# Conditional RMSNorm gated-GELU feed-forward with quantised down projection and residual

A Trainium2 kernel in Tile, and a series of changes to it. Each change is traced through the code, then its result is given.

The kernel normalises each token row, scales it by a conditioning vector, and forms the gated up projection from F16 high and low parts, with seven products from batch 1 on; the results wait in the 18 slots of `H`. While batch `b` is projected, the hidden values of batch `b - 1` are rounded to integers, piece by piece, into `q_view(b - 1)`, which lies over the half of `R` that held that batch's turned inputs. `Pair` objects then multiply those integers by ternary weights, with sums of blocks in place of some products, and the residual is added on the way out. PE does the products, DVE and ACT share evacuation and rounding, POOL takes element-wise sums and the maxima across partitions, and SP issues most of the loads and stores. The `Filler` queues decide at build time where each piece falls in the text, and accesses to the same bytes are ordered as the text has them.

## The inputs

The reference program's inputs, by name, type and shape:

~~~text
x: float32 [4, 1024, 512]
cond_256: float32 [4, 128]
L0_cond_norm_w: float32 [512, 128]
L0_cond_up_w: float32 [4096, 512]
L0_cond_down_w: float32 [512, 2048]
~~~

## The kernel

This version passes the check below. Parts that the changes do not touch are left out, as marked.

~~~python
from contextlib import ExitStack
import concourse.bass as bass
import concourse.tile as tile
from concourse import bass_isa, mybir
from concourse.masks import make_identity
from concourse._compat import with_exitstack
F32 = mybir.dt.float32
F16 = mybir.dt.float16
BF16 = mybir.dt.bfloat16
F8 = mybir.dt.float8e4
I32 = mybir.dt.int32
AF = mybir.ActivationFunctionType
ALU = mybir.AluOpType
AX = mybir.AxisListType
PSUM = bass.MemoryType.PSUM
P = 128
EXPONENT = 0x7F800000
MAGIC = 1.5 * 2.0**23
EPS = 1e-6
W_UP = 2.0**12
X_UP = 2.0**8
C_ALL = 7
SX = {0: 0, 1: 1, 4: 2, 5: 3, 6: 4}
SY = {3: 0, 2: 1}
W_AT = {
# ... lines 26 to 38 left out
):
    nc = tc.nc
    PE, ACT, DVE, POOL, SP = nc.tensor, nc.scalar, nc.vector, nc.gpsimd, nc.sync
    B, S, D = x.shape
    C = cond.shape[1]
    FF = down_w.shape[1]
    TOK = 512
    HALF = D // 2
    NA = TOK // P
    NK = D // P
    NJ = FF // P
# ... lines 50 to 52 left out
    cpool = ctx.enter_context(tc.tile_pool(name="const", bufs=1))
    sm = ctx.enter_context(tc.tile_pool(name="small", bufs=2))
    wpool = ctx.enter_context(tc.tile_pool(name="work", bufs=2))
    psum = ctx.enter_context(tc.tile_pool(name="psum", bufs=2, space=PSUM))
    ident = cpool.tile([P, P], F32, name="ident")
    neghalf = cpool.tile([P, 4], F32, name="neghalf")
    DVE.memset(neghalf, -0.5)
    one = cpool.tile([P, 1], F32, name="one")
    DVE.memset(one, 1.0)
    ones = one.to_broadcast([P, P])
    R = cpool.tile([P, 2, NA * 2048], F32, name="R")
    M_AT = NA * C_ALL * HALF
    NSLOT = NJ + 2
    H = cpool.tile([P, NSLOT, 2, TOK], F32, name="H")
    wd = cpool.tile([P, 2, 4, NJ // 2, P], BF16, name="wd")
    wd8 = wd.bitcast(F8).rearrange("p c k j (o y) -> p c k j o y", y=2)
    SXY = cpool.tile([P, 2, 7, 2, HALF], F16, name="SXY")
# ... lines 70 to 83 left out
    def t_view(b):
        v = R[:, b % 2].bitcast(F16)[:, : NA * C_ALL * 2 * HALF]
        return v.rearrange("p (a c l k t) -> p a c l k t", a=NA, c=C_ALL, l=2, k=2)
    def q_view(b):
        v = R[:, b % 2].bitcast(BF16)
        return v.rearrange("p (a h j t) -> p a h j t", a=NA, h=2, j=NJ)
    def m_view(b, h):
        return R[:, b % 2, M_AT + TOK * h : M_AT + TOK * (h + 1)]
    XP = R[:, 0, 0:4096].bitcast(F16)
    XP = XP.rearrange("p (l k t) -> p l k t", l=2, k=NK)
# ... lines 94 to 97 left out
    def s_tile(g):
        if g >= NJ:
            return SXY[:, (g + 1) % 2]
        return S_more if g % 3 == 2 else SXY[:, g % 3]
    def h_slots(g, n=1):
        s = g % NSLOT
        return H[:, s : s + n]
    def pow2_floor(t):
        ti = t.bitcast(I32)
        DVE.tensor_scalar(ti, ti, EXPONENT, None, ALU.bitwise_and)
    def bank(tag, bufs, shape=None, name=None):
        return psum.tile(shape or [P, TOK], F32, name=name or tag, tag=tag, bufs=bufs)
    def po_bank(name, shape=None):
        return bank("po", 3, shape, name)
    scT = cpool.tile([P, NK, B], F32, name="scT")
    dx = cpool.tile([P, B], F32, name="dx")
    ux = cpool.tile([P, B], F32, name="ux")
# ... lines 115 to 119 left out
    def cond_load_rest():
        v = cond[1:].rearrange("b c -> (b c)").partition_broadcast(P)
        ACT.dma_start(out=cb[:, 1:].rearrange("p b c -> p (b c)"), in_=v)
    def cond_first_row():
        pc = bank("B", 1, name="pc")
        PE.matmul(pc[:, :C], ones[:1, :], cn, start=True, stop=True)
        return pc
    def cond_scale(b, rows):
        for k in range(NK):
            DVE.scalar_tensor_tensor(
                dots, nw[:, k], 1.0, rows[:, :C], ALU.mult, ALU.mult, accum_out=scT[:, k, b : b + 1]
            )
# ... lines 132 to 139 left out
    def cond_largest(b0, b1):
        v = scT[:, :, b0:b1]
        DVE.tensor_scalar(v, v, 1.0, None, ALU.add)
        mx = sm.tile([P, B], F32, name=f"mx_{b0}", tag="mx")[:, : b1 - b0]
# ... lines 144 to 147 left out
    def cond_over(mx, b0, b1, tag):
        pm = bank(tag, {"po": 3}.get(tag, 2), [B, P], f"pm_{b0}")[: b1 - b0]
        PE.transpose(pm, mx, ident)
        return pm
    def cond_range(pm, b0, b1):
        n = b1 - b0
        d4 = sm.tile([B, 1], F32, name=f"d4_{b0}", tag="d4")[:n]
# ... lines 155 to 157 left out
        dg = sm.tile([B, B], F32, name=f"dg_{b0}", tag="dg")[:n, :n]
        DVE.tensor_scalar(dg, ident[:n, :n], d4, 1.0 / X_UP, ALU.mult, ALU.mult)
        return dg
    def cond_spread(dg, b0, b1, tag):
        n = b1 - b0
        pd = bank(tag, {"po": 3}.get(tag, 2), [P, B], f"pd_{b0}")[:, :n]
        PE.matmul(pd, ones[:n, :], dg, start=True, stop=True)
        return pd
    def cond_undo(pd, b0, b1):
        DVE.reciprocal(ux[:, b0:b1], pd)
        if b0 == 0:
            DVE.tensor_scalar(scT[:, :, 0], scT[:, :, 0], ux[:, 0:1], None, ALU.mult)
        DVE.tensor_copy(dx[:, b0:b1], pd)
    def cond_rows():
        for b in range(1, B):
            SP.dma_start(out=rows_dram[b].rearrange("(k p) -> p k", p=P), in_=scT[:, :, b])
    def cond_load_scale(b):
        sc = wpool.tile([P, D], F32, name=f"sc_{b}", tag="sc", bufs=1)
        SP.dma_start(out=sc, in_=rows_dram[b].partition_broadcast(P))
        return sc
    def cond_bring(b, sc):
        DVE.tensor_scalar(sc, sc, ux[:, b : b + 1], None, ALU.mult)
    sw = cpool.tile([P, NJ, 2], F32, name="sw")
    sg0 = sm.tile([P, NJ, 2], F32, name="sg_0", tag="sg")
    up_v = up_w.rearrange("(t j p) d -> j p t d", t=2, p=P)
    W_SLOT = {1: 12, 2: 13, 0: 14}
    iv = {}
    pw = {}
    def wn(j):
        return H[:, W_SLOT[j % 3]]
    def wf(j):
        return H[:, 11 if j == 2 else 15 + j % 2].rearrange("p t (n f) -> p (t n) f", n=2)
    sf = H[:, 17].rearrange("p t (n f) -> p (t n) f", n=2)
    def w_load(j, ts=(1, 0)):
        for t in ts:
            SP.dma_start(out=wn(j)[:, t], in_=up_v[j][:, t])
    def w_largest(j, t0=0, t1=2):
        t = slice(t0, t1)
        am = sm.tile([P, 2], F32, name=f"wam_{j}_{t0}", tag="wam")[:, t]
        DVE.tensor_reduce(am, wn(j)[:, t], AX.X, ALU.max, apply_absolute_value=True)
        return am
    def w_factor(j, am, t0=0, t1=2):
        t = slice(t0, t1)
        pow2_floor(am)
        DVE.tensor_scalar(sw[:, j, t], am, 2.0**-100, 1.0 / W_UP, ALU.max, ALU.mult)
        if j not in iv:
            iv[j] = sm.tile([P, 2], F32, name=f"iv_{j}", tag="iv", bufs=3)
        DVE.reciprocal(iv[j][:, t], sw[:, j, t])
    def w_range(j, t0=0, t1=2):
        w_factor(j, w_largest(j, t0, t1), t0, t1)
    def w_gain(j):
        DVE.tensor_scalar(sg0[:, j, :], sw[:, j, :], dx[:, 0:1], None, ALU.mult)
    def w_scale(j, ts=(1, 0), eng=POOL):
        for t in ts:
            w, r = wn(j)[:, t], iv[j][:, t : t + 1]
# ... lines 213 to 225 left out
    def a_parts(j):
        s = s_tile(j)
        return s[:, 0:2], A21[:, j % 3], s[:, 5]
# ... lines 229 to 244 left out
    def w_evac(j):
        for n in range(2):
            ACT.copy(wf(j)[:, 2 * n : 2 * n + 2].rearrange("p n f -> p (n f)"), pw[j][n])
    def s_sums(j):
        a11, a12, a21, a22 = (wf(j)[:, n] for n in range(4))
        POOL.tensor_tensor(sf[:, 0], a21, a22, ALU.add)
        POOL.tensor_tensor(sf[:, 2], a11, a21, ALU.subtract)
        POOL.tensor_tensor(sf[:, 1], sf[:, 0], a11, ALU.subtract)
        POOL.tensor_tensor(sf[:, 3], a12, sf[:, 1], ALU.subtract)
    def s_parts(j):
        s = s_tile(j)
        return (s[:, 2:5], sf[:, 0:3]), (s[:, 6:7], sf[:, 3:4])
    def s_high(j):
        for s, f in s_parts(j):
            ACT.copy(s[:, :, 0], f)
    def s_low(j, eng):
        for s, f in s_parts(j):
            eng.tensor_tensor(s[:, :, 1], f, s[:, :, 0], ALU.subtract)
    def s_spill(j):
        SP.dma_start(out=s_dram[j], in_=s_tile(j).rearrange("p c w f -> p (c w f)"))
    CUT = 5 * 2 * HALF
    def s_load_x(g):
        s = s_tile(g)[:, 0:5].rearrange("p c w f -> p (c w f)")
        SP.dma_start(out=s, in_=s_dram[g % NJ, :, :CUT])
    def s_load_y(g):
        s = s_tile(g)[:, 5:7].rearrange("p c w f -> p (c w f)")
        SP.dma_start(out=s, in_=s_dram[g % NJ, :, CUT:])
    wmean = cpool.tile([P, 1], F32, name="wmean")
    wsc = cpool.tile([P, 1], F32, name="wsc")
    wsum = cpool.tile([P, 2 * NK], F32, name="wsum")
    HF = FF // 2
    ND = 2 * NK
    def d_part(n):
        return R[:, 1, n * HF : (n + 1) * HF]
    def d_at(n):
        return n // 4 + 2 * (n % 2), n // 2 % 2, n % 2
    def d_load(n):
        c, u, _ = d_at(n)
        SP.dma_start(out=d_part(n), in_=down_w[c * P : (c + 1) * P, u * HF : (u + 1) * HF])
    def d_sum(n):
        jk = wpool.tile([P, HF], BF16, name=f"djk_{n}", tag="gm", bufs=1)
        ACT.activation(jk, d_part(n), AF.Abs, accum_out=wsum[:, n : n + 1])
    def d_total():
        part = sm.tile([P, 1], F32, name="wpart", bufs=1)
        DVE.tensor_reduce(part, wsum, AX.X, ALU.add)
        return part
    def d_mean(part):
        pm = po_bank("pmean", [P, 1])
        PE.matmul(pm, ones, part, start=True, stop=True)
        DVE.tensor_scalar(wmean, pm, 1.0 / (D * FF), 1e-5, ALU.mult, ALU.max)
        DVE.reciprocal(wsc, wmean)
    def d_round(n):
        dn = d_part(n)
        DVE.tensor_scalar(dn, dn, wsc, 1.0, ALU.mult, ALU.min)
        DVE.tensor_scalar(dn, dn, -1.0, MAGIC, ALU.max, ALU.add)
    tn = []
    def d_put(n):
        _, u, y = d_at(n)
        if y == 0:
            tn.append(wpool.tile([P, HF], BF16, name=f"tn_{n}", tag="v"))
# ... lines 305 to 308 left out
    def w_block(name):
        k, y = W_AT[name]
        return wd8[:, :, k, :, :, y]
    D_SUMS = [("T1", "B12", "B11"), ("T2", "B22", "T1"), ("T3", "B22", "B12"), ("T4", "B21", "T2")]
    def d_sums(n):
        o, m, l = (w_block(name) for name in D_SUMS[n])
        for c in range(2):
            POOL.tensor_tensor(o[:, c], m[:, c], l[:, c], ALU.subtract, saturate=False)
    def rsqrt(ssq, rs):
        DVE.tensor_scalar(ssq, ssq, 1.0 / D, EPS, ALU.mult, ALU.add)
        POOL.tensor_tensor(rs, ssq, neghalf[:, : rs.shape[-1]], ALU.pow)
    class Tokens:
        def __init__(self, b, a, at=None, nx_at=None):
            self.b, self.a = b, a
            if at is None:
                self.xn = wpool.tile([P, 2, D], F32, name=f"xn_{b}_{a}", tag="xn", bufs=1)
                self.xt = wpool.tile([P, 4, HALF], F32, name=f"xt_{b}_{a}", tag="xt", bufs=1)
            else:
                v = h_slots(at, 2)
                self.xn = v[:, 0]
                self.xt = v[:, 1].rearrange("p h (n d) -> p (h n) d", n=2)
            self.nx_at = nx_at
        def load(self):
            SP.dma_start(out=self.xn, in_=xv[self.b, self.a])
        def norm(self):
            b, a = self.b, self.a
            jk = self.xt.rearrange("p (h n) d -> p h (n d)", h=2)
            ssq = sm.tile([P, 2], F32, name=f"ssq_{b}_{a}", tag="ssq")
            self.rs = sm.tile([P, 2], F32, name=f"rs_{b}_{a}", tag="rs")
# ... lines 338 to 341 left out
            rsqrt(ssq, self.rs)
        def scale(self, sc):
            xn, xt = self.xn, self.xt
            for h in range(2):
# ... lines 346 to 351 left out
            if self.b > 1:
                self.sums()
        def sums(self):
            xn, xt = self.xn, self.xt
            b11, b21 = xn[:, 0, :HALF], xn[:, 0, HALF:]
            b12, b22 = xn[:, 1, :HALF], xn[:, 1, HALF:]
            POOL.tensor_tensor(xt[:, 3], b22, b12, ALU.subtract)
            POOL.tensor_tensor(xt[:, 1], b12, b11, ALU.subtract)
            POOL.tensor_tensor(xt[:, 2], xt[:, 3], b11, ALU.add)
            POOL.tensor_tensor(xt[:, 0], b21, xt[:, 2], ALU.subtract)
# ... lines 362 to 368 left out
        def high(self):
            if self.nx_at is None:
                self.nx = wpool.tile(
# ... lines 372 to 380 left out
        def low(self, eng):
            for n, f in self.parts():
                eng.tensor_tensor(n[:, :, 1], f, n[:, :, 0], ALU.subtract)
        def turn(self):
            SP.dma_start_transpose(
                t_view(self.b)[:, self.a].rearrange("p c l k t -> p (c l k) t"),
                self.nx.rearrange("p c l d -> p (c l d)"),
            )
    TERMS = [(w, 1 - w, k) for w in (1, 0) for k in range(2)] + [(0, 0, k) for k in range(2)]
    def product(c, g, ps, start, stop):
        s = s_tile(g)[:, SX[c] if c in SX else 5 + SY[c]]
        s = s.rearrange("p w (k f) -> p w k f", k=2)
        tv = t_view(g // NJ)
        o = ps.rearrange("p (a t) -> p a t", t=P)
        for n, (w, l, k) in enumerate(TERMS):
            PE.matmul(
                o, s[:, w, k, :], tv[:, :, c, l, k, :],
                start=start and n == 0, stop=stop and n == len(TERMS) - 1,
                skip_group_check=True,
            )
# ... lines 401 to 413 left out
    def gains(b):
        sg[b] = sm.tile([P, NJ, 2], F32, name=f"sg_{b}", tag="sg")
        DVE.tensor_scalar(sg[b], sw, dx[:, b : b + 1], None, ALU.mult)
    def gain(g, t):
        return sg[g // NJ][:, g % NJ, t : t + 1]
    def h_half(g, h):
        return h_slots(g)[:, 0, h]
    def nothing():
        pass
    def plain_half(j, h, between=nothing):
        pg = bank(*(("A", 2) if h or j == 1 else ("B", 1)), name=f"pg_{j}_{h}")
        plain(j, 1, h, pg)
        t1 = wpool.tile([P, TOK], F32, name=f"g_{j}_{h}", tag="t1")
# ... lines 427 to 431 left out
    def plain_first(between):
# ... lines 433 to 438 left out
        for n, (t, w, l, k) in enumerate(order):
            if n in between:
                between[n]()
            a = [gate[:, 0], gate[:, 1]] if t else [a21, a22]
            a = a[k // 2].rearrange("p w (k f) -> p w k f", k=2)
            PE.matmul(
                ps[t], a[:, w, k % 2, :], XP[:, l, k, :TOK],
                start=w + l + k == 0, stop=l == 1 and k == NK - 1,
            )
        t1 = wpool.tile([P, TOK], F32, name="g_0_0", tag="t1")
        ACT.activation(t1, ps[1], AF.Gelu, scale=gain(0, 1))
        DVE.scalar_tensor_tensor(h_half(0, 0), ps[0], gain(0, 0), t1, ALU.mult, ALU.mult)
    live = {}
    def slot(
        g, x=nothing, y=nothing, z=nothing, early=nothing, mid=(nothing,) * 3, late=nothing
    ):
        up = g < B * NJ
        prev = live.pop(g - 1, None)
        def first_value():
            product(5, g, cur["A"], False, True)
            cur["t2"] = wpool.tile([P, TOK], F32, name=f"t2_{g}", tag="t2")
            ACT.copy(cur["t2"], cur["A"])
        early()
        if up:
            cur = live[g] = {}
            cur["A"] = bank("A", 2, name=f"A_{g}")
            product(0, g, cur["A"], True, True)
            pb = bank("B", 1, name=f"B_{g}")
            ACT.copy(pb, cur["A"])
            cur["E"] = bank("E", 2, name=f"E_{g}")
            product(4, g, cur["E"], True, True)
            cur["v"] = wpool.tile([P, TOK], F32, name=f"v_{g}", tag="v")
            ACT.copy(cur["v"], cur["E"])
            if not prev:
                first_value()
            product(1, g, pb, False, True)
            cur["t1"] = wpool.tile([P, TOK], F32, name=f"t1_{g}", tag="t1")
            ACT.activation(cur["t1"], pb, AF.Gelu, scale=gain(g, 1))
        if prev:
            product(3, g - 1, prev["A"], False, True)
            DVE.scalar_tensor_tensor(
                h_half(g - 1, 0), prev["A"], gain(g - 1, 0), prev["t1"], ALU.mult, ALU.mult
            )
        x()
        if up and prev:
            first_value()
        mid[0]()
        y()
        if prev:
            product(2, g - 1, prev["E"], False, True)
            DVE.tensor_tensor(prev["t2"], prev["E"], prev["t2"], ALU.add)
            ACT.activation(prev["t2"], prev["t2"], AF.Gelu, scale=gain(g - 1, 1))
        mid[1]()
        if up:
            product(6, g, cur["A"], False, True)
            DVE.tensor_tensor(cur["v"], cur["A"], cur["v"], ALU.add)
        mid[2]()
        if prev:
            DVE.scalar_tensor_tensor(
                h_half(g - 1, 1), prev["v"], gain(g - 1, 0), prev["t2"], ALU.mult, ALU.mult
            )
        late()
        z()
    def pair_max(b, i, h):
        v = h_slots(b * NJ + 2 * i, 2)[:, :, h].rearrange("p j t -> p t j")
        m = m_view(b, h)
        if i == 0:
            return [lambda: DVE.tensor_reduce(m, v, AX.X, ALU.max, apply_absolute_value=True)]
        gm = []
        def largest():
            gm.append(wpool.tile([P, TOK], F32, name=f"gm_{b}_{i}_{h}", tag="gm", bufs=1))
            DVE.tensor_reduce(gm[0], v, AX.X, ALU.max, apply_absolute_value=True)
        return [largest, lambda: DVE.tensor_tensor(m, m, gm[0], ALU.max)]
    ready = sm.tile([P, 1], F32, name="ready", bufs=1)
    DVE.memset(ready, 0.0)
    def get_ready():
        POOL.partition_all_reduce(ready, ready, P, bass_isa.ReduceOp.max)
    def am_tile(b):
        return wpool.tile([P, 2 * TOK], F32, name=f"am_{b}", tag="am", bufs=1)
    def token_max(b, h, am):
        c = slice(h * TOK, (h + 1) * TOK)
        POOL.partition_all_reduce(am[:, c], m_view(b, h), P, bass_isa.ReduceOp.max)
    def token_scale(h, am):
        c = slice(h * TOK, (h + 1) * TOK)
        yield 0.5, lambda: DVE.tensor_scalar(
            am[:, c], am[:, c], 1e-5, 1.0 / 127.0, ALU.max, ALU.mult
        )
        def part(n):
            c = slice(n * P, (n + 1) * P)
            return lambda: DVE.reciprocal(am[:, c], am[:, c])
        for n in range(h * NA, (h + 1) * NA):
            yield 0.9, part(n)
    def token_turn(b, am, h0=0, h1=2):
        c = slice(h0 * TOK, h1 * TOK)
        SP.dma_start(out=am_dram[b : b + 1, c], in_=am[0:1, c])
    def token_undo(b, dq, h0=0, h1=2):
        n = slice(h0 * NA, h1 * NA)
        v = am_dram[b : b + 1, h0 * TOK : h1 * TOK].rearrange("o (n p) -> p (o n)", p=P)
        SP.dma_start(out=dq[:, n], in_=v)
        def bring():
            DVE.reciprocal(dq[:, n], dq[:, n])
            DVE.tensor_scalar(dq[:, n], dq[:, n], wmean, None, ALU.mult)
        return bring
    def grid_of(b, i, h):
        return h_slots(b * NJ + 2 * i, 2)[:, :, h], q_view(b)[:, :, h, 2 * i : 2 * i + 2]
    def by_tile(v):
        return v.rearrange("p j (a t) -> p a j t", a=NA)
    def quant_scale(b, i, h, s):
        v, _ = grid_of(b, i, h)
        r = s[:, h * TOK : (h + 1) * TOK].rearrange("p (o t) -> p o t", o=1)
        DVE.tensor_tensor(v, v, r.to_broadcast([P, 2, TOK]), ALU.mult)
    def quant_round(b, i, h):
        v, q = grid_of(b, i, h)
        DVE.tensor_scalar(q, by_tile(v), MAGIC, MAGIC, ALU.add, ALU.subtract)
    def quant_up(b, i, h):
        v, _ = grid_of(b, i, h)
        ACT.activation(v, v, AF.Copy, bias=MAGIC)
    def quant_down(b, i, h):
        v, q = grid_of(b, i, h)
        ACT.activation(q, by_tile(v), AF.Copy, bias=-MAGIC)
    def rows_of(b, h, a):
        r = b * S + h * TOK + a * P
        return slice(r, r + P)
    def down_load(b, h, a):
        xr = wpool.tile([P, D], F32, name=f"xr_{b}_{h}_{a}", tag="xr")
        SP.dma_start(out=xr, in_=xf[rows_of(b, h, a), :])
        return xr
# ... lines 566 to 574 left out
            )
    def down_end(b, h, a, po, xr, dq, c=slice(None), eng=SP):
        n = h * NA + a
        DVE.scalar_tensor_tensor(xr, po, dq[:, n : n + 1], xr, ALU.mult, ALU.add)
        eng.dma_start(out=of[rows_of(b, h, a), c], in_=xr)
    class Pair:
        def __init__(self, b, a):
            self.b, self.a = b, a
            self.s = {}
        def part(self, h, u, dt=BF16):
            v = R[:, self.b % 2].bitcast(dt)
            v = v.rearrange("p (a h u n) -> p a h u n", a=NA, h=2, u=2)
            return v[:, self.a, h, u]
        def sum1(self, place):
            self.s[1] = place.bitcast(BF16)
            POOL.tensor_tensor(self.s[1], self.part(1, 0), self.part(1, 1), ALU.add)
        def sums(self, place2=None, place4=None):
            a11, a12, a21 = self.part(0, 0), self.part(0, 1), self.part(1, 0)
            self.s[2] = place2.bitcast(F16) if place2 is not None else self.part(0, 0, F16)
            self.s[4] = place4.bitcast(F16) if place4 is not None else self.part(0, 1, F16)
            POOL.tensor_tensor(a21, a11, a21, ALU.subtract)
            POOL.tensor_tensor(self.s[2], self.s[1], a11, ALU.subtract)
            POOL.tensor_tensor(self.s[4], a12, self.s[2], ALU.subtract)
            self.s[3] = a21
        def product(self, w, name, bank, half, start, stop):
            w = w.rearrange("p (j t) -> p j t", t=P)
            t = w_block(name)
            n = NJ // 2
            for j in range(n):
                m, po = t[:, :, j], bank[:, half * HALF : (half + 1) * HALF]
                po = po.rearrange("p (c o) -> p c o", c=2)
                if start and j == 0:
                    m = m.rearrange("p (y c) o -> p y c o", y=1).to_broadcast([P, 2, 2, P])
                    po = bank.rearrange("p (y c o) -> p y c o", y=2, c=2)
                PE.matmul(
                    po, w[:, j], m, start=start and j == 0, stop=stop and j == n - 1,
                    skip_group_check=True,
                )
        def first(self, banks):
            self.banks = k1, _, k3 = banks
            self.product(self.part(0, 0), "B11", k1, 1, True, True)
            ACT.copy(k1[:, :HALF], k1[:, HALF:])
            self.product(self.s[1], "T1", k3, 0, True, True)
            self.product(self.part(0, 1), "B21", k1, 0, False, True)
        def third(self, xrs, dq):
            k1, k2, k3 = self.banks
            self.xrs, self.dq = xrs, dq
            self.product(self.s[2], "T2", k1, 1, False, True)
            ACT.copy(k2[:, HALF:], k1[:, HALF:])
            for h in range(2):
                self.onto(h, k3[:, :HALF], slice(HALF, D))
        def fourth(self):
            k1, k2, _ = self.banks
            self.product(self.s[4], "B22", k1, 1, False, True)
            self.product(self.s[3], "T3", k2, 1, False, True)
            ACT.copy(k2[:, :HALF], k2[:, HALF:])
            self.end(0)
        def fifth(self):
            self.product(self.part(1, 1), "T4", self.banks[1], 0, False, True)
            self.end(1)
        def onto(self, h, v, c):
            n = h * NA + self.a
            xr = self.xrs[h][:, c]
            DVE.scalar_tensor_tensor(xr, v, self.dq[:, n : n + 1], xr, ALU.mult, ALU.add)
        def end(self, h):
            self.onto(h, self.banks[h], slice(None))
            SP.dma_start(out=of[rows_of(self.b, h, self.a), :], in_=self.xrs[h])
    ctx.enter_context(tc.manual_schedule())
    start_t = sm.tile([P, 1], F32, name="start_t", bufs=1)
    eps = sm.tile([P, 1], F32, name="eps", bufs=1)
# ... lines 645 to 649 left out
    def first_load(n, m=1):
        SP.dma_start(
            out=X0[:, n : n + m],
            in_=xf[n * P : (n + m) * P, :].rearrange("(s p) d -> p s d", p=P),
        )
    ssq0 = sm.tile([P, 8], F32, name="ssq0", bufs=1)
    rs0 = sm.tile([P, 8], F32, name="rs0", bufs=1)
    def first_sum(n, eng=ACT):
        v, j, a = X0[:, n], junk[:, n % 4], ssq0[:, n : n + 1]
        if eng is ACT:
            ACT.activation(j, v, AF.Square, accum_out=a)
        else:
            eng.scalar_tensor_tensor(j, v, 1.0, v, ALU.mult, ALU.mult, accum_out=a)
    def rsqrt_start(t, y):
        z = sm.tile([P, NA], F32, name="newton", bufs=1)
        ACT.activation(z, t, AF.Sqrt, scale=1.0 / D, bias=eps)
        DVE.tensor_scalar(t, t, 1.0 / D, EPS, ALU.mult, ALU.add)
        DVE.reciprocal(y, z)
        DVE.tensor_tensor(z, y, y, ALU.mult)
        DVE.scalar_tensor_tensor(z, z, -0.5, t, ALU.mult, ALU.mult)
        DVE.scalar_tensor_tensor(y, z, 1.5, y, ALU.add, ALU.mult)
    def first_scale(n, eng):
        r = rs0[:, n : n + 1]
        if eng is ACT:
            ACT.activation(X0[:, n], X0[:, n], AF.Copy, scale=r)
        else:
            eng.tensor_scalar(X0[:, n], X0[:, n], r, 1.0, ALU.mult, ALU.mult)
    def first_turn(n, pts):
        for k in range(NK):
            c = (n % NA) * P
            PE.transpose(pts[k][:, c : c + P], X0[:, n, k * P : (k + 1) * P], ident)
    def first_high(h, k, pt):
        c = slice(h * TOK, (h + 1) * TOK)
        ACT.activation(XP[:, 0, k, c], pt, AF.Copy, scale=scT[:, k, 0:1])
    def first_low(h, k, pt, eng=DVE):
        c = slice(h * TOK, (h + 1) * TOK)
        eng.scalar_tensor_tensor(
            XP[:, 1, k, c], pt, scT[:, k, 0:1], XP[:, 0, k, c], ALU.mult, ALU.subtract
        )
    def keep_warm(n):
        pz = bank("A", 2, name="pz")
        for i in range(n):
            PE.matmul(pz, warm[:, :P], warm, start=True, stop=True)
# ... lines 693 to 709 left out
    keep_warm(7)
    am = w_largest(0, 1, 2)
    rsqrt_start(ssq0[:, 0:NA], rs0[:, 0:NA])
    for n, eng in ((3, DVE), (0, ACT), (2, POOL), (1, ACT)):
        first_scale(n, eng)
    w_factor(0, am, 1, 2)
    w_scale(0, (1,))
    cond_undo(pd, 0, 1)
    ptx = [po_bank(f"ptx_0_{k}") for k in range(3)] + [bank("A", 2, name="ptx_0_3")]
    for n in (3, 0, 2, 1):
        first_turn(n, ptx)
    w_turn(0, [bank("E", 2, name=f"pw_0_{t}") for t in (1, 0)], (1,))
    first_high(0, 0, ptx[0])
    w_high(0, (1,))
# ... lines 724 to 743 left out
    D_LOAD = {0: (4, 5), 1: (6, 7), 2: (0, 1), 3: (2, 3)}
    D_SUM = {1: (4, 5), 2: (6, 7), 3: (0, 1), 4: (2, 3)}
    D_ROUND = {5 + n: n for n in range(ND)}
    TOKENS = {6: 0, 8: 1, 10: 2, 12: 3}
    PAIRS = {
# ... lines 749 to 752 left out
    def first_batch(j, sc):
# ... lines 754 to 762 left out
        t = toks.get(j)
        odd = t is not None and j not in TOKENS
        if j + 1 < NJ:
            s_sums(j + 1)
        if odd:
            t.sums()
        if j + 3 < NJ:
            w_range(j + 3)
            w_gain(j + 3)
            w_scale(j + 3)
        if j == 5:
            part = d_total()
        plain_half(j, 0)
        if j == 3:
            pd = cond_spread(dg, 1, B, "po")
            cond_undo(pd, 1, B)
            cond_rows()
        pairs = PAIRS.get(j, ())
        for i, h in pairs[:2]:
            for f in pair_max(0, i, h):
                f()
        if j + 1 < NJ:
            s_high(j + 1)
            s_low(j + 1, POOL)
            s_spill(j + 1)
        if j + 2 < NJ:
# ... lines 789 to 793 left out
        if j == 5:
            d_mean(part)
        for i, h in pairs[2:]:
            for f in pair_max(0, i, h):
                f()
        if t and not odd:
            t.norm()
        if t and not odd:
            t.scale(sc)
        for n in D_SUM.get(j, ()):
            d_sum(n)
# ... lines 805 to 831 left out
    def other_half():
        ptx = [po_bank(f"ptx_1_{k}") for k in range(3)] + [bank("A", 2, name="ptx_1_3")]
        for n in range(NA, 2 * NA):
            first_turn(n, ptx)
        for k in range(NK):
            first_high(1, k, ptx[k])
            first_low(1, k, ptx[k])
    def s_all(j):
        s_high(j)
        s_low(j, POOL)
        s_spill(j)
    plain_first({6: second_part, 16: second_slot})
# ... lines 844 to 888 left out
    w_turn(4)
    w_high(4)
    w_evac(4)
    w_low(4)
    plain_half(2, 1)
    s_all(3)
    for n in D_SUM[2]:
        d_sum(n)
    for j in range(3, NJ):
        if j == 5:
            sc = cond_load_scale(1)
        if j == 6:
            cond_bring(1, sc)
        first_batch(j, sc if j >= 5 else None)
    PIECES = [
        (0, 0), (0, 1), (1, 0), (1, 1), (2, 0), (3, 0), (4, 0), (5, 0), (6, 0), (2, 1), (7, 0),
        (3, 1), (4, 1), (5, 1), (6, 1), (7, 1),
    ]
    BY_VECTOR = {(0, 0), (0, 1), (1, 0), (4, 0), (6, 0), (7, 0), (7, 1)}
    DOWN = {10: 0, 11: 1, 12: 2, 13: 3}
    SLOT_US = 9.07
    PAIR_US = 6.05 - 1.0
    OWN_US = 3.0
    class Filler:
        def __init__(self):
            self.items = []
        def add(self, slot, cost, f, due=None):
            self.items.append((slot, cost, f, due))
        def run(self, now, budget):
            n = 0
            while n < len(self.items):
                slot, cost, f, due = self.items[n]
                assert due is None or now <= due, (now, due)
                if slot > now or (cost > budget and due != now):
                    n += 1
                    if slot <= now:
                        break
                    continue
                del self.items[n]
                budget -= cost
                f(now)
            return budget
    AFTER = {"x": "y", "y": "z"}
    def after(now, n=1):
        j, p = now
        for _ in range(n):
            j, p = (j, AFTER[p]) if p in AFTER else (j + 1, "x")
        return j, p
    def add_pair(dve, act, b, i, h, at, then=None):
        steps = pair_max(b, i, h)
        for n, f in enumerate(steps):
            def go(now, f=f, last=n == len(steps) - 1):
                f()
                if last and then:
                    then(now)
            dve.add(at, 1.25 if n == 0 else 0.72, go)
    def add_pieces(dve, act, b, s, pieces, at):
        for i, h in pieces:
            slot = min(2 * i + 2, min(DOWN) - 1)
            def go(now, i=i, h=h, slot=slot):
                quant_scale(b, i, h, s)
                if (i, h) in BY_VECTOR:
                    quant_round(b, i, h)
                else:
                    act.add(after(now), 1.05, lambda now: quant_up(b, i, h), (slot, "y"))
                    act.add(after(now), 1.05, lambda now: quant_down(b, i, h), (slot, "y"))
            cost = 1.29 + (0.8 if (i, h) in BY_VECTOR else 0)
            dve.add(at, cost, go, (slot, "z" if (i, h) in BY_VECTOR else "x"))
    def old_places(a):
        if a == 0:
            v = wpool.tile([P, 2, D], F32, name="sq_0", tag="xn", bufs=1)
            u = wpool.tile([P, 4, HALF], F32, name="sr_0", tag="xt", bufs=1)
            return v[:, 0], v[:, 1], u.rearrange("p n d -> p (n d)")[:, :D]
        if a == 1:
            v = wpool.tile([P, C_ALL, 2, HALF], F16, name="sq_1", tag="nx", bufs=1)
            v = v.rearrange("p c l d -> p (c l d)").bitcast(F32)
            return [v[:, n * D : (n + 1) * D] for n in range(3)]
        v = h_slots(B * NJ, 2).rearrange("p s h t -> p (s h) t")
        return [v[:, n] for n in range(3)]
    state = {}
    for b in range(1, B):
        dve, act = Filler(), Filler()
        gains(b)
        am = am_tile(b - 1)
        dq = state[b - 1] = sm.tile([P, 2 * NA], F32, name=f"dq_{b}", tag="dq")
        last_pair = NJ // 2 - 1
        for h in range(2):
            add_pair(
                dve, act, b - 1, last_pair, h, (0, "xz"[h]),
                lambda now, h=h: token_max(b - 1, h, am),
            )
        for h in range(2):
            for cost, f in token_scale(h, am):
                dve.add((1, "x"), cost, lambda now, f=f: f())
        add_pieces(dve, act, b - 1, am, PIECES, (2, "x"))
        for i in range(NJ // 2 - 1):
            for h in range(2):
                add_pair(dve, act, b, i, h, (2 * i + 3, "x"))
        steps = {}
        pairs = {}
        if b + 1 < B:
            sc = cond_load_scale(b + 1)
            bring = lambda b=b, sc=sc: cond_bring(b + 1, sc)
            steps[1, "z"] = [(bring, (0.4, 0))]
            p0 = b * NJ + 12
# ... lines 994 to 998 left out
            ]
            for a, (at, nx_at, places) in enumerate(plan):
                def make(a=a, at=at, nx_at=nx_at, b=b):
                    toks[a] = Tokens(b + 1, a, at, nx_at)
                    toks[a].load()
                fs = [
                    make,
                    lambda a=a: toks[a].norm(),
                    lambda a=a, sc=sc: toks[a].scale(sc),
                    lambda a=a: toks[a].high(),
                    lambda a=a: toks[a].low(DVE),
                    lambda a=a: toks[a].turn(),
                ]
                costs = ((0, 0), (0, 1.6), (0, 1.5), (0, 2.1), (2.6, 0), (0, 0))
                for place, f, c in zip(places, fs, costs):
                    steps.setdefault(place, []).append((f, c))
        for j in range(NJ):
            g = b * NJ + j
            down = b + 1 < B and j in DOWN
            if down:
                pair, a = pairs[j], DOWN[j]
                xrs = [down_load(b - 1, h, a) for h in range(2)]
            left = SLOT_US + PAIR_US * down - OWN_US + 0.4
            mine = {p: [sum(c[e] for _, c in steps.get((j, p), ())) for e in range(2)] for p in "xyz"}
            left -= sum(mine[p][0] for p in "xyz")
            act_left = {"x": 2.7, "y": 2.2 if down else 1.1, "z": 0}
            def run(p):
                nonlocal left
                for f, _ in steps.get((j, p), ()):
                    f()
                if p == "x":
                    cap = min(left, 3.9 - mine["x"][0] - (0 if down else mine["y"][0]))
                    left -= cap - dve.run((j, p), cap)
                elif p == "z":
                    left = dve.run((j, p), left)
                if p != "z":
                    act.run((j, p), act_left[p] - mine[p][1])
            def early():
                if down:
                    pair.first([po_bank(f"po_{b}_{a}_{n}") for n in range(3)])
                    pair.sums()
                    next_pair()
            def next_pair():
                if j + 1 in DOWN:
                    pairs[j + 1] = Pair(b - 1, DOWN[j + 1])
                    pairs[j + 1].sum1(h_slots(g + 1)[:, 0, 0])
            mid = [nothing] * 3
            if down:
                mid = [lambda: pair.third(xrs, dq), pair.fourth, pair.fifth]
            def late():
                if b == 1 and j + 1 == min(DOWN):
                    for n in range(3):
                        PE.matmul(
                            po_bank(f"po_set_{n}").rearrange("p (a t) -> p a t", t=P),
                            s_tile(g)[:, 0, 0, :P], t_view(b)[:, :, 0, 0, 0, :],
                            start=True, stop=True,
                        )
            if b == 1 and 3 <= j < 3 + len(D_SUMS):
                d_sums(j - 3)
            if b + 1 == B and j in DOWN and DOWN[j] < 3:
                pairs[DOWN[j]] = Pair(b - 1, DOWN[j])
                places = old_places(DOWN[j])
                pairs[DOWN[j]].sum1(places[0])
                pairs[DOWN[j]].sums(*places[1:])
            if j == 4:
                token_turn(b - 1, am)
            if j == 5:
                bring_dq = token_undo(b - 1, dq)
            if j == 6:
                bring_dq()
            if j == NJ - 1:
                get_ready()
            elif b == 1 and j == 0:
                get_ready()
            slot(g, lambda: run("x"), lambda: run("y"), lambda: run("z"), early, mid, late)
            if b + 1 < B and j + 1 == min(DOWN):
                next_pair()
            if g + 2 < B * NJ and (g + 2 >= NJ + 2):
                s_load_x(g + 2)
            if g + 1 < B * NJ and (g + 1 >= NJ + 2):
                s_load_y(g + 1)
        assert not act.items and not dve.items, (b, dve.items, act.items)
    b = B - 1
    am = am_tile(b)
    dq = sm.tile([P, 2 * NA], F32, name="dq_end", tag="dq")
    last = NJ // 2 - 1
    XO = SXY.rearrange("p s c w f -> p (s c w f)").bitcast(F32)
    OLD_AT = {(0, 1): 1792, (1, 1): 2304, (0, 2): 2816, (1, 2): 0, (0, 3): 512}
    old_x = {}
    def old_load(h, a):
        if (h, a) in OLD_AT:
            at = OLD_AT[h, a]
            xr = XO[:, at : at + D]
            SP.dma_start(out=xr, in_=xf[rows_of(b - 1, h, a), :])
        else:
            xr = down_load(b - 1, h, a)
        old_x[h, a] = xr
    old = [pairs[a] for a in range(3)]
    def old_banks(a):
        if a % 2 == 0:
            return [po_bank(f"po_{b}_{a}_{n}") for n in range(3)]
        return [bank(t, 1 if t == "B" else 2, name=f"po_{b}_{a}_{t}") for t in "BAE"]
    def old_first(a):
        old[a].first(old_banks(a))
    def old_third(a):
        old[a].third([old_x[h, a] for h in range(2)], state[b - 1])
    for at in ((0, 0), (1, 0), (0, 1), (1, 1), (0, 2)):
        old_load(*at)
    old_first(0)
    def half_max(h):
        for f in pair_max(b, last, h):
            f()
        token_max(b, h, am)
    def first_half():
        half_max(0)
        old_third(0)
        old_first(1)
        old[0].fourth()
        old_third(1)
        old[0].fifth()
    slot(B * NJ, x=first_half, z=lambda: half_max(1))
    def half_steps(h):
        for _, f in token_scale(h, am):
            yield f
        for i in range(NJ // 2):
            yield lambda i=i: quant_scale(b, i, h, am)
            if i % 3 == 2:
                yield lambda i=i: quant_round(b, i, h)
            else:
                def rounds(i=i):
                    quant_up(b, i, h)
                    quant_down(b, i, h)
                yield rounds
    XR = R[:, (b - 1) % 2, 0 : 2 * NA * D].rearrange("p (n d) -> p n d", d=D)
    def last_loads():
        for n in range(2 * NA):
            SP.dma_start(out=XR[:, n], in_=xf[rows_of(b, n // NA, n % NA), :])
    work = list(half_steps(0))
    work.insert(5, lambda: token_turn(b, am, 0, 1))
    for at in ((1, 2), (0, 3)):
        old_load(*at)
    old_load(1, 3)
    old_first(2)
    old[1].fourth()
    for f in work[:7]:
        f()
    old_third(2)
    old[1].fifth()
    last_loads()
    pos = [bank("AE"[h], 2, name=f"po_{b}_3_{h}") for h in range(2)]
    down_mm(b - 1, 0, 3, pos[0], range(NJ))
    for f in work[7:12]:
        f()
    old[2].fourth()
    down_mm(b - 1, 1, 3, pos[1], range(NJ))
    old[2].fifth()
    for f in work[12:16]:
        f()
# ... lines 1157 to 1160 left out
    work = list(half_steps(1))
    work.insert(5, lambda: token_turn(b, am, 1, 2))
    for h in range(2):
        bring_dq = token_undo(b, dq, h, h + 1)
        if h == 0:
            pos = [po_bank(f"po_end_0_{a}") for a in range(3)] + [bank("E", 2, name="po_end_0_3")]
        else:
            pos = [bank(t, 1 if t == "B" else 2, name=f"po_end_1_{n}") for n, t in enumerate("ABEA")]
        ys = [2] * (NA - 1) + [1 if h else 2]
        cut = NJ - 4
        for j in range(0, cut, 2):
# ... lines 1172 to 1188 left out
_INS = ["x", "cond_256", "L0_cond_norm_w", "L0_cond_up_w", "L0_cond_down_w"]
_OUTS = [((4, 1024, 512), "float32")]
def kernel(**inputs):
# ... lines 1192 to 1195 left out
    from concourse.bass_utils import run_bass_kernel_spmd as _run
    nc = _bacc.Bacc("TRN2", target_bir_lowering=False, num_devices=1)
    arrays, args = {}, []
    for name in _INS:
        a = _np.ascontiguousarray(inputs[name])
        arrays[f"in_{name}_dram"] = a
        args.append(nc.dram_tensor(f"in_{name}_dram", a.shape, _mybir.dt.from_np(a.dtype), kind="ExternalInput").ap())
    for i, (shape, dtype) in enumerate(_OUTS):
        dt = _mybir.dt.from_np(_np.dtype(dtype))
        args.append(nc.dram_tensor(f"out_{i}_dram", shape, dt, kind="ExternalOutput").ap())
# ... lines 1206 to 1211 left out
~~~

## The check

Each version is built for the chip and then run in the instruction-level simulator with its race detector on. The run must end, and the outputs must be finite and agree with the reference within bounds. A version can fail by a data race (a PSUM bank conflict among them), a semaphore race, a deadlock, NaN or inf, wrong values, a read of memory that it has not written, or a refusal by the build. The simulator fills memory that was never written with NaN and refuses most reads of bytes that still belong to an earlier tile. Tile gives a tile its slot at its first write; tiles of one tag take their slots in the order in which the code first writes them, while other ready work may be reordered; a deadlock over slots is found when the kernel is built.

## Change 1, to the kernel above

~~~diff
--- before.py
+++ after.py
@@ -944,7 +944,7 @@
             dve.add(at, 1.25 if n == 0 else 0.72, go)
     def add_pieces(dve, act, b, s, pieces, at):
         for i, h in pieces:
-            slot = min(2 * i + 2, min(DOWN) - 1)
+            slot = min(2 * i + 2, 6 if h == 0 else 8)
             def go(now, i=i, h=h, slot=slot):
                 quant_scale(b, i, h, s)
                 if (i, h) in BY_VECTOR:
@@ -1037,9 +1037,7 @@
                 if down:
                     pair.first([po_bank(f"po_{b}_{a}_{n}") for n in range(3)])
                     pair.sums()
-                    next_pair()
-            def next_pair():
-                if j + 1 in DOWN:
+                if b + 1 < B and j + 1 in DOWN:
                     pairs[j + 1] = Pair(b - 1, DOWN[j + 1])
                     pairs[j + 1].sum1(h_slots(g + 1)[:, 0, 0])
             mid = [nothing] * 3
@@ -1055,11 +1053,11 @@
                         )
             if b == 1 and 3 <= j < 3 + len(D_SUMS):
                 d_sums(j - 3)
-            if b + 1 == B and j in DOWN and DOWN[j] < 3:
-                pairs[DOWN[j]] = Pair(b - 1, DOWN[j])
-                places = old_places(DOWN[j])
-                pairs[DOWN[j]].sum1(places[0])
-                pairs[DOWN[j]].sums(*places[1:])
+            if b + 1 == B and 9 <= j < 12:
+                pairs[j] = Pair(b - 1, j - 9)
+                places = old_places(j - 9)
+                pairs[j].sum1(places[0])
+                pairs[j].sums(*places[1:])
             if j == 4:
                 token_turn(b - 1, am)
             if j == 5:
@@ -1071,8 +1069,6 @@
             elif b == 1 and j == 0:
                 get_ready()
             slot(g, lambda: run("x"), lambda: run("y"), lambda: run("z"), early, mid, late)
-            if b + 1 < B and j + 1 == min(DOWN):
-                next_pair()
             if g + 2 < B * NJ and (g + 2 >= NJ + 2):
                 s_load_x(g + 2)
             if g + 1 < B * NJ and (g + 1 >= NJ + 2):
@@ -1093,7 +1089,7 @@
         else:
             xr = down_load(b - 1, h, a)
         old_x[h, a] = xr
-    old = [pairs[a] for a in range(3)]
+    old = [pairs[9 + a] for a in range(3)]
     def old_banks(a):
         if a % 2 == 0:
             return [po_bank(f"po_{b}_{a}_{n}") for n in range(3)]
~~~

The change sets earlier due slots for the quantisation pieces, issues `sum1` for the next pair in `early` from slot 9, and builds the last batch's pairs in slots 9 to 11. Two things are to be checked: whether the `Filler` queues issue every piece by its new due slot, and whether all pieces `sum1` reads or whose `H` slot it overwrites precede it.

In `PIECES` order the `dve` dues are now (2,z), (2,z), (4,z), (4,x), (6,x), (6,x), (6,z), (6,x), (6,z), (6,x), (6,z), then slot 8 for five. `run` stops at an item over budget unless `due == now`, so a piece is missed only behind an item with a later due or with none; the items without a due that stand before the pieces are unchanged. Such inversions end with `(2, 1)`. In the kernel above that piece had the same due (6,x) behind the same items, and its `assert` held with the same costs and budgets. From `(7, 0)` on the dues never fall, nor do those of `act`: 4, 6, 6, 6, 6, 8, 8, 8, 8. Earlier pieces only free later budget, so both queues empty.

`sum1` reads `part(1, 0)` and `part(1, 1)`, the eight `h == 1` pieces, all issued in slot 8 or before; `early` opens slot 9. Its place is the `H` slot of value `j - 1` of the older batch. For `j` 9 to 12 these are values 8 to 11, pieces `(4, 0)` and `(5, 0)`, due in slot 6.

In the last batch `h_slots(B * NJ, 2)` is slots 10 and 11, values 14 and 15, due in slots 6 and 8. `old` reads `pairs[9 + a]`, the keys written.

Verdict: it passes the check.

Result: the version passed the check.

## Change 2, to the kernel above

~~~diff
--- before.py
+++ after.py
@@ -587,16 +587,16 @@
             return v[:, self.a, h, u]
         def sum1(self, place):
             self.s[1] = place.bitcast(BF16)
-            POOL.tensor_tensor(self.s[1], self.part(1, 0), self.part(1, 1), ALU.add)
+            DVE.tensor_tensor(self.s[1], self.part(1, 0), self.part(1, 1), ALU.add)
         def sums(self, place2=None, place4=None):
             a11, a12, a21 = self.part(0, 0), self.part(0, 1), self.part(1, 0)
             self.s[2] = place2.bitcast(F16) if place2 is not None else self.part(0, 0, F16)
             self.s[4] = place4.bitcast(F16) if place4 is not None else self.part(0, 1, F16)
-            POOL.tensor_tensor(a21, a11, a21, ALU.subtract)
-            POOL.tensor_tensor(self.s[2], self.s[1], a11, ALU.subtract)
-            POOL.tensor_tensor(self.s[4], a12, self.s[2], ALU.subtract)
+            DVE.tensor_tensor(a21, a11, a21, ALU.subtract)
+            DVE.tensor_tensor(self.s[2], self.s[1], a11, ALU.subtract)
+            DVE.tensor_tensor(self.s[4], a12, self.s[2], ALU.subtract)
             self.s[3] = a21
-        def product(self, w, name, bank, half, start, stop):
+        def product(self, w, name, bank, half, start, stop, both=False):
             w = w.rearrange("p (j t) -> p j t", t=P)
             t = w_block(name)
             n = NJ // 2
~~~

The change moves the four element-wise operations of `Pair.sum1` and `Pair.sums` from POOL to DVE and adds an unused `both` parameter to `product`. Two things are to be checked: whether DVE's in-order queue can wait for the matmuls of `pair.first` without a cycle through the `po` banks, and whether the in-place BF16-to-F16 results stay exact on DVE.

In `early`, `pair.first` stands before `pair.sums`. Its matmuls read `part(0, 0)`, `self.s[1]` and `part(0, 1)`, and `sums` overwrites the first and last, so DVE waits for PE there. PE needs `self.s[1]`, which DVE computed a slot earlier, and two of the three `po` banks. From slot 11 on the preceding pair held those; their last DVE readers are the `onto` calls of `third`, `fourth` and `fifth`, in the preceding slot's `mid`. At slot 10 any such reader is older still. All of that lies ahead of `sums` on DVE, so no wait points back at it. In the last batch `old_places` keeps `s[2]` and `s[4]` out of `R`, and no `first` has been issued yet.

The quantised values are integers of at most 127. `self.s[1]` and the new `a21` reach 254, and BF16 holds integers to 256. `s[2]` reaches 381 and `s[4]` 508, and F16 holds them to 2048. The Trainium skill's page "VectorE: DVE Perf Modes" gives FP32 arithmetic and no 2-port mode for `tensor_tensor`, so each two-byte element replaces itself in step. `s[2]` takes `self.s[1]`, not the replaced `a21`. `both` has a default and no reader.

Verdict: it passes the check.

Result: the version passed the check.

## Change 3, on top of change 1

~~~diff
--- before.py
+++ after.py
@@ -944,7 +944,7 @@
             dve.add(at, 1.25 if n == 0 else 0.72, go)
     def add_pieces(dve, act, b, s, pieces, at):
         for i, h in pieces:
-            slot = min(2 * i + 2, 6 if h == 0 else 8)
+            slot = min(2 * i + 2, min(DOWN) - 1)
             def go(now, i=i, h=h, slot=slot):
                 quant_scale(b, i, h, s)
                 if (i, h) in BY_VECTOR:
~~~

The change restores the due slot `min(2 * i + 2, min(DOWN) - 1)` for quantisation pieces and leaves the rest as it stands. Two things are to be checked: whether every piece with `h == 1` has written `q_view(b - 1)` before the `sum1` of slot 9 reads it, and whether piece `(4, 0)` is finished before `h_slots(g + 1)[:, 0, 0]` is overwritten.

Nine pieces are rounded on ACT, two items of 1.05 each, with `(6, 1)` last. For `b == 1`, `dve` cannot reach `(1, 0)` in slot 2: slots 1 and 2 hold at most 12.94, while `token_scale` and two pieces take 12.38. So `(1, 1)` falls in slot 3 at the earliest, and the first ACT item at (3,y). Budgets of 2.7 and 1.1 pass at most three items a slot: one, then fifteen in slots 4 to 8. `steps` only subtract, and the due of `(3, 1)`, (8,y), forces no item beyond the twelfth. Items 17 and 18, `quant_up` and `quant_down` of `(6, 1)`, come in slot 9, as due (9,y) permits.

`sum1` stands in `early`, before `run("x")` of that slot. For `a` = 0 it reads elements 3584 to 3839 of `R[:, 0]` while they hold the high plane of `XP`, F16 values raised by `X_UP`. F16 8.0 is 0x4800, which BF16 reads as 131072. In slot 10, `sums` writes `self.s[1]` minus `a11` to `part(0, 0, F16)` in `R`, beyond 65504, giving inf.

Piece `(4, 0)` precedes `(2, 1)`, due (6,x), so its `H` slot is free. The integer product is lost in `R`.

Verdict: it produces NaN or inf.

Result: the version produced NaN or inf.

~~~text
NonfiniteError: R_72 has 63917 nonfinite elements, 48.764801025390625%
~~~

## Change 4, on top of change 1

~~~diff
--- before.py
+++ after.py
@@ -1107,15 +1107,20 @@
         token_max(b, h, am)
     def first_half():
         half_max(0)
+        scale = [f for _, f in token_scale(0, am)]
         old_third(0)
         old_first(1)
         old[0].fourth()
+        for f in scale[:3]:
+            f()
         old_third(1)
         old[0].fifth()
-    slot(B * NJ, x=first_half, z=lambda: half_max(1))
+        for f in scale[3:]:
+            f()
+        token_turn(b, am, 0, 1)
+    mid = (nothing, lambda: old_first(2), nothing)
+    slot(B * NJ, x=first_half, z=lambda: half_max(1), mid=mid)
     def half_steps(h):
-        for _, f in token_scale(h, am):
-            yield f
         for i in range(NJ // 2):
             yield lambda i=i: quant_scale(b, i, h, am)
             if i % 3 == 2:
~~~

The change moves half 0's `token_scale` steps into `first_half` and adds a `token_turn` there, passes `old_first(2)` through `mid`, and drops `token_scale` from `half_steps`. Two things are to be checked: whether the `po` banks of `old[2]` are free when taken and hold its products at `old_third(2)`, and whether each half of `am` is scaled before `quant_scale` uses it.

`old[0]` holds the three `po` banks until `old[0].fifth()`, inside `first_half`, so `mid[1]` finds them free. The later line `old_first(2)` remains and computes the products again: `part(0, 0)`, `part(0, 1)` and `s[1]` are unchanged, `start=True` opens the banks afresh, and `self.banks` names the second trio. `old_third(2)` therefore reads valid products; the first call is only extra work.

`token_scale(0, am)` yields five steps; `scale[:3]` and `scale[3:]` run them all before `quant_scale` of half 0. The second `token_turn` of that half sends the same bytes. For half 1, `half_max(1)` leaves the raw maximum m in `am[:, 512:1024]`. `half_steps(1)` was where `token_scale(1, am)` came from, and it now begins with `quant_scale`.

So half 1 is multiplied by m instead of 127/m. `token_turn(b, am, 1, 2)` sends m, and `token_undo` inverts it, so the size is restored but the rounding step is 1/m instead of m/127. The integers reach m squared rather than 127, a coarser grid for m below 11.3. Tokens 512 to 1023 of batch 3 carry a rounding error that the reference does not have.

Verdict: it gives wrong values.

Result: the version gave wrong values.

~~~text
output 0 (4, 1024, 512): relative error 2.116e-02 (under 2e-2 is asked for); farthest at (3, 698, 213): 0.8073092699050903 for 0.4690381586551666
~~~
